# A change to a kernel

A Trainium2 kernel in Tile. Each change is traced through the code before it is run; then its result is given, and at the end why.

## The inputs

The reference program's inputs, by name, type and shape:

~~~text
x: float32 [16, 1024, 256]
adj: int32 [1024, 1024]
L0_gnn_W: float32 [256, 256]
L0_gnn_a: float32 [128]
L1_gnn_W: float32 [256, 256]
L1_gnn_a: float32 [512, 1]
L2_gnn_W: float32 [256, 256]
L2_gnn_a: float32 [4, 128]
L3_gnn_W: float32 [256, 256]
L3_gnn_a: float32 [512, 1]
~~~

## The kernel

This version passes the check below.

~~~python
from contextlib import ExitStack
import concourse.bass as bass
import concourse.tile as tile
from concourse import mybir
from concourse._compat import with_exitstack
from concourse.masks import make_identity
F32 = mybir.dt.float32
BF16 = mybir.dt.bfloat16
I32 = mybir.dt.int32
U8 = mybir.dt.uint8
AF = mybir.ActivationFunctionType
ALU = mybir.AluOpType
AX = mybir.AxisListType
PSUM = bass.MemoryType.PSUM
P = 128
EPS = 1e-5
SHIFT = 60.0
STREAMS = 4
WBUFS = 18
FOUR = (-4, -3, -2, -1, 0, 0, 1, 1, 2, 2, 3, 3, 4, 4, 5, 5, 6, 7, 7, 10)
ONE = (2, 2, 4, 4, 5, 5, 6, 6, 7, 7, 6, 6, 7, 7, 8, 8, 8, 9, 9, 11)
SOON = (0, 0, 1, 2, 3, 3, 4, 4, 5, 5, 5, 5, 6, 6, 7, 7, 8, 9, 9, 11)
FIRST = (-2, -2, -1, -1, 0, 0, 0, 0, 1, 1, 1, 1, 2, 2, 2, 2, 3, 3, 3, 5)
LATE = (0, 0, 1, 1, 2, 2, 3, 3, 3, 3, 3, 3, 4, 4, 4, 4, 5, 6, 6, 8)
LAYERS = [
    (4, 0.2, 0, 0),
    (1, 0.2, 0, 0),
    (4, 0.2, 128, 1),
    (1, 0.01, 0, 1),
]
@with_exitstack
def kernel_body(ctx: ExitStack, tc: tile.TileContext, x, adj, ws, avs, out):
    nc = tc.nc
    B, N, F = x.shape
    C = N // P
    K = F // P
    HALF = C // 2
    const = ctx.enter_context(tc.tile_pool(name="const", bufs=1))
    ident = const.tile([P, P], F32, name="ident")
    make_identity(nc, ident)
    neghalf = const.tile([P, C], F32, name="neghalf")
    nc.gpsimd.memset(neghalf, -0.5)
    half1 = const.tile([P, 1], F32, name="half1")
    nc.gpsimd.memset(half1, 0.5)
    ones = const.tile([P, P], F32, name="ones")
    nc.gpsimd.memset(ones, 1.0)
    identb = const.tile([P, P], BF16, name="identb")
    masks = [const.tile([P, C, N], U8, name=f"mask{i}") for i in range(2)]
    wx = []
    for l, (H, _, _, _) in enumerate(LAYERS):
        wx.append(const.tile([P, K, F + 2 * H], F32, name=f"wx{l}"))
    nbias = [const.tile([P, 1], F32, name=f"nbias{l}") for l in range(len(LAYERS))]
    rbias = [const.tile([P, 1], F32, name=f"rbias{l}") for l in range(len(LAYERS))]
    cbias = [const.tile([P, 1], F32, name=f"cbias{l}") for l in range(len(LAYERS))]
    shift60 = const.tile([P, 1], F32, name="shift60")
    nc.gpsimd.memset(shift60, SHIFT)
    warm = const.tile([P, 1], F32, name="warm")
    xpool = ctx.enter_context(tc.tile_pool(name="xpool", bufs=STREAMS))
    prep = ctx.enter_context(tc.tile_pool(name="prep", bufs=2))
    small = ctx.enter_context(tc.tile_pool(name="small", bufs=4))
    work = ctx.enter_context(tc.tile_pool(name="work", bufs=2))
    ps_g = ctx.enter_context(tc.tile_pool(name="ps_g", bufs=2, space=PSUM))
    ps_acc = ctx.enter_context(tc.tile_pool(name="ps_acc", bufs=2, space=PSUM))
    dram = ctx.enter_context(tc.tile_pool(name="dram", bufs=4, space=bass.MemoryType.DRAM))
    ps_p = ctx.enter_context(tc.tile_pool(name="ps_p", bufs=2, space=PSUM))
    L = len(LAYERS)
    steps = order_of_steps(B, L)
    xs = {}
    state = [dict() for _ in steps]
    def heads_of(t, H):
        return t[..., 0:F + H].rearrange("p c (h d) -> p c h d", h=H)
    def load_weights(l, queue=nc.sync):
        H = LAYERS[l][0]
        for k in range(K):
            queue.dma_start(out=heads_of(wx[l], H)[:, k, :, 0:F // H],
                            in_=ws[l][k * P:(k + 1) * P, :].rearrange("p (h d) -> p h d", h=H))
    def weight_columns(l):
        H, slope, hs, _ = LAYERS[l]
        D = F // H
        st = {}
        def vectors(queue=nc.sync):
            st["a"] = prep.tile([P, HALF, H, D], F32, name="e")
            queue.dma_start(
                out=st["a"][0:1, 2:4],
                in_=bass.AP(tensor=avs[l].tensor, offset=avs[l].offset,
                            ap=[[0, 1], [D, 2], [hs, H], [1, D]]))
        def spread():
            pa = ps_p.tile([P, 2, H, D], F32, name="pp")
            nc.tensor.matmul(pa.rearrange("p t h d -> p (t h d)"), lhsT=ones[0:1, :],
                             rhs=st["a"][0:1, 2:4].rearrange("p t h d -> p (t h d)"),
                             start=True, stop=True)
            nc.scalar.activation(st["a"][:, 0:2], pa, AF.Copy)
        def columns():
            for k in range(K):
                for part in range(2):
                    prod = st["a"][:, 2 + part]
                    wk = heads_of(wx[l], H)[:, k]
                    nc.vector.tensor_mul(prod, wk[:, :, 0:D], st["a"][:, part])
                    nc.vector.tensor_reduce(
                        wk[:, :, D] if part else wx[l][:, k, F + H:F + 2 * H], prod, AX.X, ALU.add)
            st["sq"] = small.tile([P, K, H], F32, name="sq", bufs=1)
            wd = heads_of(wx[l], H)[:, :, :, D]
            nc.vector.tensor_tensor(st["sq"], wd, wd, op=ALU.mult)
        def bound():
            pn = ps_p.tile([P, H], F32, name="pp")
            for k in range(K):
                nc.tensor.matmul(pn, lhsT=ones, rhs=st["sq"][:, k, :], start=(k == 0),
                                 stop=(k == K - 1))
            top = small.tile([P, 1], F32, name="top", bufs=1)
            nc.vector.tensor_reduce(top, pn, AX.X, ALU.max)
            nc.gpsimd.tensor_tensor(top, top, half1, op=ALU.pow)
            nc.gpsimd.tensor_scalar(cbias[l], top, 16.01, None, op0=ALU.mult)
            nc.gpsimd.tensor_scalar(nbias[l], top, -16.01 * slope, None, op0=ALU.mult)
            nc.gpsimd.tensor_scalar(rbias[l], top, -16.01 * (1.0 - slope), SHIFT,
                                    op0=ALU.mult, op1=ALU.add)
        return vectors, spread, columns, bound
    pairs = {}
    def mask_rows(c):
        st = {}
        def fetch_rows():
            st["raw"] = work.tile([P, N], I32, name="w", bufs=WBUFS)
            nc.sync.dma_start(out=st["raw"], in_=adj.rearrange("(p c) j -> p c j", p=P)[:, c])
        def sign():
            st["sgn"] = work.tile([P, 2, N], BF16, name="w", bufs=WBUFS)
            nc.vector.tensor_scalar(st["sgn"][:, 0], st["raw"], -1.0, 1.0, op0=ALU.max,
                                    op1=ALU.min)
        def turn():
            if c < HALF:
                if c % 2 == 0:
                    pairs[c // 2] = ps_g.tile([P, 2, C, P], BF16, name="g")
                pm = pairs[c // 2][:, c % 2]
            else:
                pm = ps_acc.tile([P, C, P], BF16, name="acc")
            st["pm"] = pm
            sgn = st["sgn"][:, 0].rearrange("p (q c) -> p c q", c=C)
            for jc in range(C):
                nc.tensor.transpose(pm[:, jc, :], sgn[:, jc, :], identb)
        def positive():
            nc.vector.tensor_scalar(masks[0][:, :, c * P:(c + 1) * P], st["pm"], 0.0, None,
                                    op0=ALU.is_gt)
        def nonzero():
            nc.scalar.activation(masks[1][:, :, c * P:(c + 1) * P], st["pm"], AF.Square)
        return fetch_rows, sign, turn, positive, nonzero
    def load(b, parts=1):
        xs[b] = xpool.tile([P, C, F], F32, name="x")
        xb = x[b].rearrange("(p c) f -> p c f", p=P)
        for i in range(parts):
            q = slice(i * C // parts, (i + 1) * C // parts)
            nc.sync.dma_start(out=xs[b][:, q], in_=xb[:, q])
    def preparation(n):
        b, l = steps[n]
        H, slope, _, _ = LAYERS[l]
        D = F // H
        st = state[n]
        def stats(half):
            if half == 0:
                st["bn"] = small.tile([P, C, 6], F32, name="bn")
            bn = st["bn"]
            for c in range(half * HALF, (half + 1) * HALF):
                nc.vector.bn_stats(bn[:, c, :], xs[b][:, c, :])
            if n == 0:
                q = slice(half * HALF, (half + 1) * HALF)
                if half == 1:
                    combine_end(slice(0, HALF), nc.vector)
                combine(q, nc.vector)
                if half == 1:
                    combine_end(q, nc.vector)
            elif half == 1:
                combine(slice(0, C), nc.gpsimd)
                combine_end(slice(0, C), nc.gpsimd)
        def combine(q, engine):
            bn = st["bn"]
            m0, s0, m1, s1 = (bn[:, q, i] for i in (1, 2, 4, 5))
            if q.start == 0:
                st["rstd"] = small.tile([P, C], F32, name="rstd")
                st["shift"] = small.tile([P, C], F32, name="shift")
                st["dev"] = small.tile([P, C], F32, name="dev")
            rstd, shift, dev = (st[i][:, q] for i in ("rstd", "shift", "dev"))
            engine.tensor_tensor(dev, m0, m1, op=ALU.subtract)
            engine.tensor_tensor(dev, dev, dev, op=ALU.mult)
            engine.tensor_scalar(dev, dev, 0.25, EPS, op0=ALU.mult, op1=ALU.add)
            engine.tensor_tensor(rstd, s0, s1, op=ALU.add)
            engine.tensor_scalar(rstd, rstd, 1.0 / F, None, op0=ALU.mult)
            engine.tensor_tensor(rstd, rstd, dev, op=ALU.add)
            nc.gpsimd.tensor_tensor(rstd, rstd, neghalf[:, q], op=ALU.pow)
            engine.tensor_tensor(shift, m0, m1, op=ALU.add)
        def combine_end(q, engine):
            rstd, shift = (st[i][:, q] for i in ("rstd", "shift"))
            engine.tensor_tensor(shift, shift, rstd, op=ALU.mult)
            engine.tensor_scalar(shift, shift, -0.5, None, op0=ALU.mult)
        def normalise(half):
            xn = st["xn", half] = prep.tile([P, HALF, F], F32, name="xn")
            for q in range(HALF):
                c = half * HALF + q
                nc.scalar.activation(xn[:, q, :], xs[b][:, c, :], AF.Identity,
                                     bias=st["shift"][:, c:c + 1], scale=st["rstd"][:, c:c + 1])
        def transpose(half, k):
            if k == 0:
                st["hT", half] = prep.tile([P, K, HALF * P], F32, name="hT")
            pt = ps_p.tile([P, HALF, P], F32, name="pp")
            for q in range(HALF):
                nc.tensor.transpose(pt[:, q, :], st["xn", half][:, q, k * P:(k + 1) * P], ident)
            nc.scalar.activation(st["hT", half][:, k, :], pt.rearrange("p q i -> p (q i)"),
                                 AF.Relu)
        def project(c):
            if c == 0:
                st["whx"] = prep.tile([P, C, F + 2 * H], F32, name="whx", bufs=3)
                st["rcol"] = small.tile([P, C, H], F32, name="rcol")
            half, q = divmod(c, HALF)
            pw = ps_p.tile([P, F + 2 * H], F32, name="pp")
            for k in range(K):
                nc.tensor.matmul(pw, lhsT=st["hT", half][:, k, q * P:(q + 1) * P],
                                 rhs=wx[l][:, k, :], start=(k == 0), stop=(k == K - 1))
            nc.scalar.activation(st["whx"][:, c, :], pw, AF.Copy)
            if q < HALF - 1:
                return
            s = slice(half * HALF, (half + 1) * HALF)
            wh = heads_of(st["whx"], H)[:, s]
            nc.scalar.activation(st["rcol"][:, s], wh[:, :, :, D], AF.Exp, bias=rbias[l],
                                 scale=1.0 - slope)
            nc.scalar.activation(wh[:, :, :, D], wh[:, :, :, D], AF.Exp, bias=nbias[l],
                                 scale=slope)
            nc.gpsimd.tensor_tensor(wh[:, :, :, 0:D], wh[:, :, :, 0:D],
                                    wh[:, :, :, D:D + 1].to_broadcast([P, HALF, H, D]),
                                    op=ALU.mult)
        def factors():
            gcol = st["gcol"] = small.tile([P, C, H], F32, name="gcol")
            nc.scalar.activation(gcol, st["whx"][:, :, F + H:F + 2 * H], AF.Relu, bias=cbias[l])
            nc.scalar.activation(gcol, gcol, AF.Exp, bias=shift60, scale=-(1.0 - slope))
        def rows():
            pt = ps_p.tile([C * H, P], F32, name="pp")
            nc.tensor.transpose(pt, st["gcol"].rearrange("p c h -> p (c h)"), ident)
            gT = small.tile([C * H, P], F32, name="gT", bufs=2)
            nc.scalar.activation(gT, pt, AF.Copy)
            st["grow"] = dram.tile([H, C, P], F32, name="grow")
            nc.sync.dma_start(out=st["grow"].rearrange("h c i -> c h i"), in_=gT)
        out = [lambda: stats(0), lambda: stats(1), lambda: normalise(0), lambda: normalise(1)]
        for half in range(2):
            out += [lambda half=half, k=k: transpose(half, k) for k in range(K)]
            out += [lambda c=c: project(c) for c in range(half * HALF, (half + 1) * HALF)]
        out += [factors, rows, lambda: fetch_heads(n + 1), lambda: None]
        return [(at, piece) for at, piece in zip(agenda_of[n], out, strict=True)]
    def fetch(n, h):
        gs = state[n]["gs", h] = work.tile([P, N], F32, name="gs", bufs=2)
        nc.sync.dma_start(out=gs, in_=state[n]["grow"][h].rearrange("c i -> (c i)")
                          .partition_broadcast(P))
    def broadcast(n, h):
        g = state[n]["g", h] = ps_g.tile([P, N], F32, name="g")
        nc.scalar.activation(g, state[n]["gs", h], AF.Copy)
    def weights(n, h, jc):
        w = state[n]["w", h, jc] = work.tile([P, N], F32, name="w", bufs=WBUFS)
        nc.vector.scalar_tensor_tensor(w, state[n]["g", h], state[n]["rcol"][:, jc, h:h + 1],
                                       masks[LAYERS[steps[n][1]][3]][:, jc, :],
                                       op0=ALU.max, op1=ALU.mult)
    def aggregate(n, h, i0, per):
        H = LAYERS[steps[n][1]][0]
        D = F // H
        st = state[n]
        if h == 0 and i0 == 0:
            st["y"] = work.tile([P, C, H, D + 1], F32, name="y")
        acc = ps_acc.tile([P, per, D + 1], F32, name="acc")
        cols = P // 2 if H > 1 else P
        for q in range(per):
            for jc in range(C):
                for o in range((i0 + q) * P, (i0 + q + 1) * P, cols):
                    nc.tensor.matmul(acc[o % P:o % P + cols, q, :],
                                     lhsT=st["w", h, jc][:, o:o + cols],
                                     rhs=st["whx"][:, jc, h * (D + 1):(h + 1) * (D + 1)], start=(jc == 0),
                                     stop=(jc == C - 1))
        if n == len(steps) - 1:
            b = steps[n][0]
            y = st["y"][:, i0, 0, 0:D]
            r = small.tile([P, 1], F32, name="rlast")
            nc.vector.reciprocal(r, acc[:, 0, D:D + 1])
            nc.vector.tensor_scalar(y, acc[:, 0, 0:D], r, 0.0, op0=ALU.mult, op1=ALU.max)
            nc.vector.tensor_add(xs[b][:, i0, :], xs[b][:, i0, :], y)
            nc.sync.dma_start(out=out[b].rearrange("(p c) f -> p c f", p=P)[:, i0],
                              in_=xs[b][:, i0, :])
            return
        nc.scalar.activation(st["y"][:, i0:i0 + per, h, :], acc, AF.Copy)
    def finish(n):
        b, l = steps[n]
        H = LAYERS[l][0]
        D = F // H
        st = state[n]
        def views(half):
            s = slice(half * HALF, (half + 1) * HALF)
            return (xs[b][:, s, :].rearrange("p c (h d) -> p (c h) d", h=H),
                    st["y"][:, s, :, 0:D].rearrange("p c h d -> p (c h) d"),
                    st["r"][:, s, :].rearrange("p c h -> p (c h)"))
        def divide():
            st["r"] = small.tile([P, C, H], F32, name="r")
            nc.vector.reciprocal(st["r"], st["y"][:, :, :, D])
        def scaled(half):
            xh, yh, r = views(half)
            engine = nc.vector if H > 1 and half == 0 else nc.gpsimd
            engine.tensor_tensor(yh, yh, r[:, :, None].to_broadcast([P, HALF * H, D]),
                                 op=ALU.mult)
            if l < L - 1:
                e = st["e", half] = prep.tile([P, HALF * H, D], F32, name="e")
                nc.gpsimd.tensor_scalar(e, yh, 0.0, -3.0e38, op0=ALU.min, op1=ALU.max)
        def exponential(half):
            if l < L - 1:
                nc.scalar.activation(st["e", half], st["e", half], AF.Exp)
        def add(half):
            xh, yh, r = views(half)
            if l < L - 1:
                e = st["e", half]
                nc.vector.scalar_tensor_tensor(e, e, -1.0, yh, op0=ALU.add, op1=ALU.max)
                nc.gpsimd.tensor_add(xh, xh, e)
                return
            nc.vector.scalar_tensor_tensor(xh, yh, 0.0, xh, op0=ALU.max, op1=ALU.add)
        def store(half):
            nc.sync.dma_start(
                out=out[b].rearrange("(p c) f -> p c f", p=P)[:, half * HALF:(half + 1) * HALF],
                in_=xs[b][:, half * HALF:(half + 1) * HALF, :])
            if half == 1 and b + STREAMS < B:
                load(b + STREAMS)
        at = (0, 0, 0, 0, 1, 1, 1) if H > 1 else (0, 0, 1, 1, 2, 2, 3)
        return list(zip(at, (divide, lambda: scaled(0), lambda: exponential(0), lambda: scaled(1),
                             lambda: exponential(1), lambda: add(0), lambda: add(1)))) + (
                    [(4, lambda: store(0)), (4, lambda: store(1))] if l == L - 1 else [])
    def groups(n):
        if LAYERS[steps[n][1]][0] == 1:
            return [(0, i, 1) for i in range(C)]
        return [(h, i, HALF) for h in range(LAYERS[steps[n][1]][0]) for i in (0, HALF)]
    tiles = [(n, h, jc) for n, (b, l) in enumerate(steps) for h in range(LAYERS[l][0])
             for jc in range(C)]
    place = {t: i for i, t in enumerate(tiles)}
    done = {"tiles": 0, "g": 0, "gs": 0, "rows": 0, "free": 0, "prepared": 0}
    agenda = []
    def prepare(upto):
        while agenda and agenda[0][0] <= upto:
            _, n, piece, last = agenda.pop(0)
            piece()
            if last:
                done["prepared"] = n + 1
    def plan(n):
        new = preparation(n)
        agenda.extend((at, n, piece, i == len(new) - 1) for i, (at, piece) in enumerate(new))
        agenda.sort(key=lambda a: a[:2])
    def fetch_heads(below=0):
        done["rows"] = max(done["rows"], below)
        while done["gs"] < min(done["g"] + 2 * C, len(tiles)):
            n, h, _ = tiles[done["gs"]]
            if n >= done["rows"]:
                break
            fetch(n, h)
            done["gs"] += C
    def emit_tiles(upto, must=False):
        while done["tiles"] < min(upto, len(tiles)):
            i = done["tiles"]
            while done["g"] <= min(i + C // 2, len(tiles) - 1):
                n, h, _ = tiles[done["g"]]
                if n >= done["prepared"]:
                    if i < done["g"] or not must:
                        break
                    prepare(max(a[0] for a in agenda if a[1] == n))
                broadcast(n, h)
                done["g"] += C
                fetch_heads()
            if i >= done["g"]:
                return
            weights(*tiles[i])
            done["tiles"] += 1
    last, agenda_of = {}, []
    for n, (b, l) in enumerate(steps):
        free = 8 * (last[b % STREAMS] + 1) + (8 if l == 0 else 2) if b % STREAMS in last else -99
        last[b % STREAMS] = n
        start = 8 * (n - 2)
        kind = ONE if LAYERS[l][0] == 1 else SOON if n < 4 else FOUR
        if free > start + kind[0]:
            kind = LATE
            start = max(free, agenda_of[-1][0] + 5)
        agenda_of.append([start + k for k in kind] if n > 1 else FIRST)
        if n > 2:
            was = agenda_of[n - 1]
            assert agenda_of[n][2] >= was[4] and agenda_of[n][3] >= was[10]
    ending = []
    later = {}
    with tc.manual_schedule():
        blocks = [mask_rows(c) for c in range(C)]
        layer = [weight_columns(l) for l in range(L)]
        layer[0][0](nc.scalar)
        load(0, 2)
        load_weights(0)
        for c in range(C):
            blocks[c][0]()
        load(1)
        load_weights(1)
        nc.scalar.activation(warm, half1, AF.Exp)
        nc.vector.tensor_copy(identb, ident)
        layer[0][1]()
        first = [piece for _, piece in preparation(0)]
        def sign(c):
            if c < C:
                blocks[c][1]()
                blocks[c][2]()
            if c > 0:
                blocks[c - 1][3]()
        for i in (0, 1, 2, 3):
            first[i]()
        layer[0][2]()
        first[4]()
        first[5]()
        layer[0][3]()
        sign(0)
        for i, c in ((6, 1), (8, 2), (10, 3), (12, 4), (14, 5)):
            first[i]()
            first[i + 1]()
            sign(c)
        for piece in first[16:]:
            piece()
        for c in (4, 5, 0, 1, 2, 3):
            blocks[c][4]()
        sign(6)
        sign(7)
        sign(8)
        done["prepared"] = 1
        plan(1)
        planned = 2
        for _ in range(2):
            agenda.pop(0)[2]()
        emit_tiles(C, must=True)
        blocks[6][4]()
        blocks[7][4]()
        prepare(-1)
        for i in range(2, STREAMS):
            load_weights(i)
            load(i)
        for l, at in ((1, 1), (2, 8 * 3 + 3), (3, 8 * 5 + 3)):
            for i, piece in zip((0, 1, 2, 8), layer[l]):
                later[at + i] = piece
        for n in range(len(steps)):
            for k, (h, i0, per) in enumerate(groups(n)):
                while planned < len(steps) and agenda_of[planned][0] <= 8 * n + k:
                    plan(planned)
                    planned += 1
                emit_tiles(place[n, h, C - 1] + 1, must=True)
                aggregate(n, h, i0, per)
                if i0 + per == C:
                    done["free"] = place[n, h, C - 1] + 1
                while ending and ending[0][0] <= k:
                    ending.pop(0)[1]()
                if 8 * n + k in later:
                    later[8 * n + k]()
                prepare(8 * n + k)
                ahead = 6 if per > 1 else 3
                emit_tiles(min(done["tiles"] + ahead, done["free"] + WBUFS))
            for _, piece in ending:
                piece()
            ending = finish(n) if n < len(steps) - 1 else []
def order_of_steps(B, L):
    depth = B // STREAMS * L
    one = [[(k // L * STREAMS + s, k % L) for k in range(depth)] for s in range(STREAMS)]
    turns = [0, 1, 2, 0, 3, 1, 2] + [0, 3, 1, 0, 2, 1, 3, 2] * (depth // 2 - 2)
    turns += [0, 3, 1, 0, 2, 3, 1, 2, 3]
    return [one[s].pop(0) for s in turns]
_OUT = ((16, 1024, 256), "float32")
def kernel(**inputs):
    import numpy as np
    import concourse.bacc as bacc
    from concourse.bass_utils import run_bass_kernel_spmd
    nc = bacc.Bacc("TRN2", target_bir_lowering=False, num_devices=1)
    arrays, aps = {}, {}
    for name, a in inputs.items():
        a = np.ascontiguousarray(a)
        arrays[f"in_{name}"] = a
        aps[name] = nc.dram_tensor(f"in_{name}", a.shape, mybir.dt.from_np(a.dtype),
                                   kind="ExternalInput").ap()
    out = nc.dram_tensor("out_0", _OUT[0], mybir.dt.from_np(np.dtype(_OUT[1])),
                         kind="ExternalOutput").ap()
    with tile.TileContext(nc) as tc:
        kernel_body(tc, aps["x"], aps["adj"], [aps[f"L{l}_gnn_W"] for l in range(4)],
                         [aps[f"L{l}_gnn_a"] for l in range(4)], out)
    r = run_bass_kernel_spmd(nc, [arrays], core_ids=[0])
    return r.results[0]["out_0"]
~~~

## The check

Each version is built for the chip and then run in the instruction-level simulator with its race detector on. The run must end, and the outputs must be finite and agree with the reference within bounds. A version can fail by a data race, a semaphore race, a deadlock, NaN or inf, wrong values, a read of memory that it has not written, or a refusal by the build. The simulator fills memory that was never written with NaN and refuses most reads of bytes that still belong to an earlier tile. Tile gives a tile its slot at its first write; tiles of one tag take their slots in the order in which the code first writes them, while other ready work may be reordered; a deadlock over slots is found when the kernel is built. The race detector takes semaphore waits and drains, with what follows from them, as order. Queue order serves between TensorE's matmuls and transposes, except in the row-tile case below; on another engine it does not order a compute instruction's write after an earlier compute instruction's read, whatever the distance. It also counts as data races, when nothing orders them, two engines on one PSUM bank and 32-partition quadrant, reads included; two matmuls from different row tiles of one tiling mode into one bank and quadrant; and two Pool instructions in which different Q7 cores both read or both write the same 16 partitions, the cores being counted from each operand's start partition. A wait on an engine's compute instruction covers its earlier compute instructions. Most reads of SBUF or PSUM bytes last written under another tensor's name are refused, padding included.

## Change 1, to the kernel above

~~~diff
--- before.py
+++ after.py
@@ -17,11 +17,11 @@
 SHIFT = 60.0
 STREAMS = 4
 WBUFS = 18
-FOUR = (-4, -3, -2, -1, 0, 0, 1, 1, 2, 2, 3, 3, 4, 4, 5, 5, 6, 7, 7, 10)
-ONE = (2, 2, 4, 4, 5, 5, 6, 6, 7, 7, 6, 6, 7, 7, 8, 8, 8, 9, 9, 11)
-SOON = (0, 0, 1, 2, 3, 3, 4, 4, 5, 5, 5, 5, 6, 6, 7, 7, 8, 9, 9, 11)
-FIRST = (-2, -2, -1, -1, 0, 0, 0, 0, 1, 1, 1, 1, 2, 2, 2, 2, 3, 3, 3, 5)
-LATE = (0, 0, 1, 1, 2, 2, 3, 3, 3, 3, 3, 3, 4, 4, 4, 4, 5, 6, 6, 8)
+FOUR = (-8, -8, -5, -3, -2, -1, -1, 0, 0, 0, 0, 0, 0, 2, 2, 2, 2, 3, 8, 8, 10)
+ONE = (2, 2, 2, 4, 4, 5, 5, 6, 6, 6, 6, 6, 6, 8, 8, 8, 8, 8, 10, 10, 12)
+SOON = (0, 0, 0, 1, 2, 3, 3, 4, 4, 5, 5, 5, 5, 6, 6, 7, 7, 8, 9, 9, 11)
+FIRST = (-2, -2, -2, -1, -1, 0, 0, 0, 0, 1, 1, 1, 1, 2, 2, 2, 2, 3, 3, 3, 5)
+LATE = (0, 0, 0, 1, 1, 2, 2, 3, 3, 3, 3, 3, 3, 4, 4, 4, 4, 5, 6, 6, 8)
 LAYERS = [
     (4, 0.2, 0, 0),
     (1, 0.2, 0, 0),
@@ -165,7 +165,8 @@
                 combine(q, nc.vector)
                 if half == 1:
                     combine_end(q, nc.vector)
-            elif half == 1:
+        def combine_all():
+            if n > 0:
                 combine(slice(0, C), nc.gpsimd)
                 combine_end(slice(0, C), nc.gpsimd)
         def combine(q, engine):
@@ -234,7 +235,7 @@
             nc.scalar.activation(gT, pt, AF.Copy)
             st["grow"] = dram.tile([H, C, P], F32, name="grow")
             nc.sync.dma_start(out=st["grow"].rearrange("h c i -> c h i"), in_=gT)
-        out = [lambda: stats(0), lambda: stats(1), lambda: normalise(0), lambda: normalise(1)]
+        out = [lambda: stats(0), lambda: stats(1), combine_all, lambda: normalise(0), lambda: normalise(1)]
         for half in range(2):
             out += [lambda half=half, k=k: transpose(half, k) for k in range(K)]
             out += [lambda c=c: project(c) for c in range(half * HALF, (half + 1) * HALF)]
@@ -293,11 +294,13 @@
             nc.vector.reciprocal(st["r"], st["y"][:, :, :, D])
         def scaled(half):
             xh, yh, r = views(half)
-            engine = nc.vector if H > 1 and half == 0 else nc.gpsimd
-            engine.tensor_tensor(yh, yh, r[:, :, None].to_broadcast([P, HALF * H, D]),
-                                 op=ALU.mult)
+            rb = r[:, :, None].to_broadcast([P, HALF * H, D])
             if l < L - 1:
                 e = st["e", half] = prep.tile([P, HALF * H, D], F32, name="e")
+                if H > 1:
+                    nc.vector.scalar_tensor_tensor(e, yh, 0.0, rb, op0=ALU.min, op1=ALU.mult)
+            nc.gpsimd.tensor_tensor(yh, yh, rb, op=ALU.mult)
+            if l < L - 1 and H == 1:
                 nc.gpsimd.tensor_scalar(e, yh, 0.0, -3.0e38, op0=ALU.min, op1=ALU.max)
         def exponential(half):
             if l < L - 1:
@@ -317,7 +320,7 @@
             if half == 1 and b + STREAMS < B:
                 load(b + STREAMS)
         at = (0, 0, 0, 0, 1, 1, 1) if H > 1 else (0, 0, 1, 1, 2, 2, 3)
-        return list(zip(at, (divide, lambda: scaled(0), lambda: exponential(0), lambda: scaled(1),
+        return list(zip(at, (divide, lambda: scaled(0), lambda: scaled(1), lambda: exponential(0),
                              lambda: exponential(1), lambda: add(0), lambda: add(1)))) + (
                     [(4, lambda: store(0)), (4, lambda: store(1))] if l == L - 1 else [])
     def groups(n):
@@ -375,7 +378,7 @@
         agenda_of.append([start + k for k in kind] if n > 1 else FIRST)
         if n > 2:
             was = agenda_of[n - 1]
-            assert agenda_of[n][2] >= was[4] and agenda_of[n][3] >= was[10]
+            assert agenda_of[n][3] >= was[5] and agenda_of[n][4] >= was[11]
     ending = []
     later = {}
     with tc.manual_schedule():
@@ -398,18 +401,18 @@
                 blocks[c][2]()
             if c > 0:
                 blocks[c - 1][3]()
-        for i in (0, 1, 2, 3):
+        for i in (0, 1, 3, 4):
             first[i]()
         layer[0][2]()
-        first[4]()
         first[5]()
+        first[6]()
         layer[0][3]()
         sign(0)
-        for i, c in ((6, 1), (8, 2), (10, 3), (12, 4), (14, 5)):
+        for i, c in ((7, 1), (9, 2), (11, 3), (13, 4), (15, 5)):
             first[i]()
             first[i + 1]()
             sign(c)
-        for piece in first[16:]:
+        for piece in first[17:]:
             piece()
         for c in (4, 5, 0, 1, 2, 3):
             blocks[c][4]()
@@ -437,6 +440,7 @@
                     plan(planned)
                     planned += 1
                 emit_tiles(place[n, h, C - 1] + 1, must=True)
+                print("AUD", n, k, steps[n], done["tiles"] - place[n, h, 0], done["free"]+WBUFS-done["tiles"], flush=True)
                 aggregate(n, h, i0, per)
                 if i0 + per == C:
                     done["free"] = place[n, h, C - 1] + 1
~~~

### Trace

1. The hunks in order.
   - Agenda tables: `FOUR`, `ONE`, `SOON`, `FIRST`, `LATE` grow from 20 to 21 entries. `FOUR` now begins at -8. They time writes to tags `bn`, `rstd`, `shift`, `xn`, `hT`, `pp`, `whx`, `rcol`, `gcol`.
   - `stats`: the Pool combine moves into a new piece, `combine_all`.
   - `out` list: `combine_all` becomes index 2, so later pieces move up by one.
   - `scaled`: for H>1 `e` comes from one VectorE op on the undivided `yh`; the product into `yh` is on Pool for both halves.
   - `finish`: `scaled(1)` comes before `exponential(0)`.
   - Assertion indices and the prologue indices of `first` are shifted by one.
   - A `print` of numbers at build time.

2. Lengths. Pieces: 2 stats, combine, 2 normalise, then twice (2 transposes + 4 projects), then 4: 5+12+4 = 21. Each table counts to 21, so `zip(..., strict=True)` holds. Indices: 3 and 4 normalise, 5 and 6 transpose half 0, 7 to 10 project, 11 and 12 transpose half 1, 13 to 16 project, 17 factors, 18 rows, 19 fetch. The prologue runs 0, 1, 3, 4, then 5, 6, then pairs 7/8 to 15/16, then 17 on. It skips `combine_all`, a no-op for n = 0. Plan 1 pops two stats by hand; its combine at -2 and normalises at -1 run in `prepare(-1)`. Consistent.

3. `scaled`. `e = min(yh,0)*r`, with r = 1/(positive sum), equals the old min of the product. Operands are SBUF, shape `[P, HALF*H, D]`, with `rb` a zero-step broadcast. `e` is emitted before Pool overwrites `yh`, and Tile orders that write after the read. For H = 1 Pool writes `e` after the product. `exponential` follows its own half in both `at` tuples. The print touches no instruction. Do the two `e` tiles clash with the `weight_columns` tile of the same tag? Its `vectors` pieces run at 9, 27 and 43, with k of 1, 3 and 3, after `add(1)` at k = 1; closed by `while ending and ending[0][0] <= k` standing before `later`.

4. Steps by stream. `turns` has 7+48+9 = 64 entries. From n = 7 to 54 odd steps are H=4 and even steps H=1, with gap 5 before an H=4 step (except n = 9) and gap 3 before an H=1 step (4 at n = 8). Exceptions lie at the start and in the tail.

5. First trips. n = 4: start 16, first entry 8; assertion 13>=13 and 14>=14. n = 7: previous step of the stream is 3, free = 34 > 32, so `LATE` with start max(34, 34+5) = 39. n = 9: free = 50 > 48, so `LATE` with start 55. `whx` for n = 7 is first written at 39+3 = 42, in step 5: live are 5, 6, 7. For n = 9 it is at 58, in step 7: live 7, 8, 9. Both fit `bufs=3`.

6. Middle trip, n = 11: start 72, free = 58 <= 64, `FOUR`. normalise at 69 and 70, against step 10's transposes at 69 and 70; the sort key `a[:2]` puts n = 10 first. hT half 1 of n = 11 comes at 72, where step 10's last projects also fall at 72 and precede it. `whx` is first written at 72, in step 9, after step 8's last aggregate at 71: live 9, 10, 11. Tight but sufficient. For n = 15 (l = 0), free = 96 equals 104-8, and the load was emitted at 8*11+4 = 92.

7. Tail. Stream 3 occurs at ..., 53, 56, 60, 63; step 56 is its 14th turn (l = 1), step 60 its 15th (l = 2, H=4). The gap is 4. For n = 60: start = 8*58 = 464, `kind[0]` = -8 gives 456, and free = 8*57+2 = 458 > 456. The branch `kind = LATE` is taken. With the old -4 it was 460, and `LATE` was not chosen. Step 59 (stream 2, previous 54, free 442 <= 448) stays `FOUR` with first entry 448, so `start = max(458, 453)` = 458.
   The assertion does not stop this: 459 >= 455 and 459 >= 456.

8. Does `whx` still fit at n = 60? Index 7 of `LATE` is 3, so project(0) is emitted at 461 = 8*57+5, i.e. in step 57 after the aggregate of k = 5. `whx` of 58 was first written at 8*56+6 = 454, that of 59 at 8*57+0 = 456. Step 57 has H=4: groups k = 6 and 7 (head 3) still read its tile by `rhs=st["whx"][:, jc, h * (D + 1):(h + 1) * (D + 1)]`, emitted after 461. Live at that point are 57, 58, 59 and the new 60: four tiles on `bufs=3`.

9. Can the release still arrive? The ACT copy `nc.scalar.activation(st["whx"][:, c, :], pw, AF.Copy)` of step 60 needs the slot of step 57, freed only by TensorE matmuls of k = 6, 7. Before those in the emitted order TensorE has projects 1 to 3 of step 60, also at 461. `pp` has two banks: project(0) and project(1) take them, and project(2)'s matmul needs the first, which that ACT copy must drain. So ACT waits for late TensorE matmuls, and TensorE waits for ACT. `manual_schedule` keeps the written order, so nothing lifts k = 6, 7 over the projects. A cycle over slots, certain on every schedule.

10. Another fault at the same place: stats(1) of step 60 is at 458, i.e. step 57 with k = 2. `finish(56)` has H=1 with `at` = (0,0,1,1,2,2,3), so `add(1)` comes at k = 3. The statistics of half 1 of `xs[15]` are taken before layer 1's residual is added, while `normalise(1)` at 459 reads the updated data. If the kernel ran, batch 15 would be off. n = 7 and n = 9 escape because their starts are 39 and 55.

11. Remaining tail steps: 61 starts at 474 (free 466), 62 at 482, 63 at 490 with free 490; nothing new.

12. Ranking. The stale statistics need a run to show. The slot cycle on tag `whx` appears while the kernel is built, before any value is computed, and depends on no timing. Forecast: the build should find instructions waiting on each other for ever at step 60's first project.

Verdict before the run: it deadlocks (chance of passing: 4 in 100).

### Result

The version deadlocked.

~~~text
DeadlockException: Deadlock detected!
Tile whx_28542 (needed by I-28547, InstActivation from kernel.py::215) is waiting for a slot of tag 'whx' (without tag= or offset=, a tile's tag is its name) of pool 'prep' (bufs=3); all of that tag's slots are held by whx_27096, whx_27884, whx_28048.
Tile pp_28552 (needed by I-28553, InstMatmult from kernel.py::213) is waiting for a slot of tag 'pp' (without tag= or offset=, a tile's tag is its name) of pool 'ps_p' (bufs=2); all of that tag's slots are held by pp_28544, pp_28548.
If the tiles on a line above must be live at the same time, raise bufs= for their tag or give some of them another tag.
  line 477, in kernel: with tile.TileContext(nc) as tc:
~~~

## Trying a fix

Steps 7 to 9 of the trace found it: `whx_28542` is step 60's tile at 461; the three holders are the tiles of steps 57, 58 and 59, and `pp_28552` is project(2)'s bank. `LATE` needs a later start, which also cures step 10's statistics.

~~~diff
--- before.py
+++ after.py
@@ -375,5 +375,5 @@
         if free > start + kind[0]:
             kind = LATE
-            start = max(free, agenda_of[-1][0] + 5)
+            start = max(free, start - 1, agenda_of[-1][0] + 5)
         agenda_of.append([start + k for k in kind] if n > 1 else FIRST)
         if n > 2:
~~~

Step 60 starts at 463. Its `whx` is first written at 466, in step 58, when only 58, 59 and 60 are live. Statistics at 463 follow `add(1)` at 459, and the last piece at 471 precedes step 60's tiles. Steps 7 and 9 keep 39 and 55. The remaining risk is a value or race fault that the failed build hid, in `scaled` or the moved agendas; none is visible, so passing is likely. Chance of passing: 88 in 100.

The patched version passed the check.

The run confirms that `start - 1` breaks the slot cycle; the patched version was not run on a chip. It cures the fault: step 60's pieces move past the aggregates that free `whx`. It keeps every part of the change and gives up only earlier preparation there, statistics at 463 where `FOUR` would ask for 456. Holding back to 458 only the entries of `FOUR` that fall below `free` would put `project(0)` at 464, after step 57's last aggregate at 463, but `stats(1)` would stay at 458, before `add(1)` at 459, so step 10's fault would remain.

## Why change 1 failed

The rule comes from the code's slot counts and the message: while all three slots of a tag are held, the first write of the next tile waits until one of their tiles has had its last use, here the last read of the tile three steps back. With the written order kept by `manual_schedule`, that wait never ends if the read stands on its engine behind work that itself waits for the write, as the aggregates of k = 6 and 7 stand behind `project(2)`. A first write placed after that read in the written order avoids this.

Before the change `FOUR` began at -4. Step 60's first entry was 460, not below `free` = 458, so `FOUR` stayed and `project(0)` fell at 465, after step 57's last aggregate at 463.

On a chip. The build stops while the instructions are being ordered, so no program exists and nothing reaches a chip.

The trace in hindsight. The forecast was right; steps 7 to 9 decided it, and their numbers recount.

Step 3 is false where it says "`vectors` pieces run at 9, 27 and 43": with `at` = 1 and offset 0 the first runs at 1, and 9 is that layer's `bound`. At 1 no `ending` exists yet, so the conclusion survives. Step 4 is false where it excepts only n = 9 from the gap of 5 before an H=4 step: n = 7 follows step 3 of its stream with a gap of 4.

The result settles the slot cycle. Step 10's second fault never ran, since the build stopped first: `stats(1)` at 458 precedes `add(1)` at 459. The patched version lacks it, since step 60's statistics start at 463.

To carry over. When an offset table that also decides a fallback branch is changed, evaluate that branch for the irregular steps, at the start and in the tail, and compare the first write of each rotating tile there with the last read of the tile whose slot it needs. Where the write comes first in the written order, check whether that read stands behind work that waits for the write. Check too that each piece moved earlier still follows the writes of the data it reads.
